# A change to a kernel

A Trainium2 kernel in raw Bass. Each change is traced through the code before it is run; then its result is given, and at the end why.

## The inputs

From the reference program:

~~~python
kernel_name = 'mk_gnn_preln_d4_gnn_r8_d6eeb2'
~~~

The reference program's inputs, by name, type and shape:

~~~text
x: float32 [1250, 512]
src: int32 [21250]
dst: int32 [21250]
edge_attr_128: float32 [21250, 128]
edge_weight: float32 [21250]
edge_weight1: float32 [21250, 1]
L0_gnn_W_self: float32 [512, 512]
L0_gnn_W_neigh: float32 [512, 512]
L0_gnn_bias: float32 [512]
L0_gnn_gamma: float32 [512]
L0_gnn_beta: float32 [512]
L1_gnn_W1: float32 [512, 256]
L1_gnn_b1: float32 [256]
L1_gnn_W2: float32 [256, 512]
L1_gnn_b2: float32 [512]
L2_gnn_W1: float32 [512, 640]
L2_gnn_b1: float32 [512]
L2_gnn_W2: float32 [512, 512]
L2_gnn_b2: float32 [512]
L2_gnn_W_ih: float32 [1536, 512]
L2_gnn_W_hh: float32 [1536, 512]
L2_gnn_b_ih: float32 [1536]
L2_gnn_b_hh: float32 [1536]
L2_gnn_gamma: float32 [512]
L2_gnn_beta: float32 [512]
L2_gnn_run_mean: float32 [512]
L2_gnn_run_var: float32 [512]
L3_gnn_W: float32 [512, 512]
L3_gnn_b: float32 [512]
~~~

## The kernel

This version passes the check below. Parts that the changes do not touch are left out, as marked.

~~~python
from contextlib import ExitStack
from itertools import islice
import concourse.bass as bass
from concourse import mybir
ACT = mybir.ActivationFunctionType
ALU = mybir.AluOpType
AX = mybir.AxisListType
F32 = mybir.dt.float32
F32R = mybir.dt.float32r
BF16 = mybir.dt.bfloat16
I32 = mybir.dt.int32
N = 1250
E = 21250
D = 512
HID = 256
NB = 10
ROW = 17
TR = 7
TE = TR * ROW
NW = 313
GW = [125, 125, 73]
GN = [125, 125, 63]
LB = 125
LT = 18
LCAP = LT * 128
# ... lines 26 to 32 stand in the diff
    def wait(self, *after):
        for t in after:
            if t is None:
                continue
            if isinstance(t, list):
                self.wait(*t)
                continue
            sem, value = t
            if self.seen.get(sem.name, 0) < value:
                self.seen[sem.name] = value
                self.ops.append(lambda e, sem=sem, value=value: e.wait_ge(sem, value))
    def do(self, fn, *after):
        self.wait(*after)
        self.n += 1
        self.ops.append(lambda e: fn(e).then_inc(self.sem, 1))
        return (self.sem, self.n)
    def quiet(self, fn, *after):
        self.wait(*after)
        self.ops.append(fn)
    def last(self):
        return (self.sem, self.n)
    def flag(self, cell, *after):
        self.wait(*after)
        def fn(e):
            self.reg = e.alloc_register("flag_" + self.sem.name)
            e.reg_load(self.reg, cell)
        self.ops.append(fn)
    def note(self):
        self.n += 1
        self.ops.append(lambda e: e.sem_inc(self.sem, 1))
        return (self.sem, self.n)
    def branch(self, fn):
        def op(e):
            with e.If_ne(self.reg, 0):
                fn(e)
        self.ops.append(op)
    def run(self, e):
        for op in self.ops:
            op(e)
class Slot:
    def __init__(self, sem):
        self.sem, self.n = sem, 0
    def load(self, eng, out, in_, *after):
        eng.wait(*after)
        self.n += 16
        eng.ops.append(lambda e: e.dma_start(out, in_).then_inc(self.sem, 16))
        return (self.sem, self.n)
def rows(b):
    return 128 if b < NB - 1 else N - 128 * (NB - 1)
def got(e, sem, n):
    e.wait_ge(sem, n)
    e.sem_inc(sem, -n)
def chain_ops(e, sem, *fns):
    for fn in fns:
        fn(e).then_inc(sem, 1)
        got(e, sem, 1)
def weave(*gens):
    gens = list(gens)
    while gens:
        for g in list(gens):
            if next(g, gens) is gens:
                gens.remove(g)
def seq(*gens):
    for g in gens:
        yield from g
def gnn(nc, io, out):
    ctx = ExitStack()
    sem = lambda name: ctx.enter_context(nc.semaphore(name))
    BASE = 16512
    def sb(name, shape, dt, off):
        return nc.alloc_sbuf_tensor_at(name, shape, dt, offset=BASE + off)
    slots = {}
    def slot(name):
        if name not in slots:
            slots[name] = Slot(sem("d_" + name))
        return slots[name]
    pe, act, dve, pool, sp = (Engine(sem(n)) for n in ("s_pe", "s_act", "s_dve", "s_pool", "s_sp"))
    off = 0
    def const(name, shape, dt):
        nonlocal off
# ... lines 113 to 130 left out
    OC = const("oc", [128, 320], BF16)
    RC = const("rc", [128, 320], BF16)
    P_WP = off
    WP = const("wp", [128, 6, 320], BF16)
# ... lines 135 to 169 left out
    P_Y = P_HI + 51200
# ... lines 171 to 184 left out
    TMP = [sb(f"tmp{i}", [128, 3, TE], F32, P_Y + 5760 + 1440 * i) for i in range(6)]
    TPI = [sb(f"tpi{i}", [128, 3, TE], I32, P_Y + 14400 + 1440 * i) for i in range(2)]
    WR = sb("wr", [128, 2, 128], F32, P_Y + 17280)
# ... lines 188 to 195 left out
    TWF = [sb(f"twf{i}", [128, 2, TE], F32, P_W1 + 3520 + 960 * i) for i in range(2)]
# ... lines 197 to 248 left out
    GW_ = [[[sb(f"gw{i}{p}{mat}", [128, 4, 384], F32R, at + 6144 * ((0, 1), (3, 2))[p][mat]) for mat in range(2)] for p in range(2)] for i, at in enumerate((P_W, P_HI + 20480))]
# ... lines 250 to 260 left out
    PS = ctx.enter_context(nc.psum_tensor("PS", [128, 4096], F32))
    def bank(b, n=1):
# ... lines 263 to 267 left out
        pool.do(lambda e, t=t: e.memset(t[:, :, :], 1.0))
    c_nh = pool.do(lambda e: e.memset(NHALF[:, :], -0.5))
    for t in (ONE_B, ONE_F, DR):
        pool.do(lambda e, t=t: e.memset(t[:, :], 1.0))
# ... lines 272 to 298 left out
    act.quiet(lambda e: e.activation(WARM[:, :], NHALF[:1, :1], ACT.Copy), c_nh)
# ... lines 300 to 310 left out
    def row_starts():
# ... lines 312 to 316 left out
        t_cmp.append(t)
# ... lines 318 to 335 left out
    def wsplit(m, k):
        t_wh[m][k] = act.do(lambda e: e.activation(WSN[m][0][:, k, :], WRAW[m][:, k, :], ACT.Copy), l_w[m][k])
        t_wl[m][k] = dve.do(lambda e: e.tensor_tensor(WSN[m][1][:, k, :], WRAW[m][:, k, :], WSN[m][0][:, k, :].bitcast(F32), ALU.subtract), t_wh[m][k])
# ... lines 339 to 351 left out
    def ht_hi(l, b, ps, hi, *after):
        n = rows(b)
        src = ps.rearrange("p (k n) -> p k n", k=4)[:, :, :n]
        t_hth[l, b] = act.do(lambda e: e.activation(hi[:, :, :n], src, ACT.Copy), t_tr[l, b], *after)
    def ht_lo(l, b, ps, hi, lo, *after):
        n = rows(b)
        src = ps.rearrange("p (k n) -> p k n", k=4)[:, :, :n]
        t_htl[l, b] = dve.do(lambda e: e.tensor_tensor(lo[:, :, :n], src, hi[:, :, :n].bitcast(F32), ALU.subtract), t_hth[l, b], *after)
    def sg(b, m):
        n = rows(b)
        ps = bank(2 + 2 * m + b % 2)[:n, :]
# ... lines 363 to 372 left out
    def g_hi(b):
        n = rows(b)
        t_gh[b] = act.do(lambda e: e.activation(G[0][:n, b, :], bank(4 + b % 2)[:n, :], ACT.Copy), t_sg[b])
# ... lines 376 to 379 left out
    def g_lo(b):
        n = rows(b)
        t_gl[b] = dve.do(lambda e: e.tensor_tensor(G[1][:n, b, :], bank(4 + b % 2)[:n, :], G[0][:n, b, :].bitcast(F32), ALU.subtract), t_gh[b])
# ... lines 383 to 402 left out
    trans(0, 1, bank(1))
    for g0, g1, n in ((0, 2, 125), (2, 3, GN[2])):
        t_idx = dve.do(lambda e, g0=g0, g1=g1, n=n: e.tensor_scalar(IDX[:n, g0:g1], bank(6)[:n, g0:g1], float(N - TR), 2.0 * ROW, ALU.min, ALU.mult), t_cnt)
    t_offs = dve.do(lambda e: e.tensor_scalar(OFFF[:, :], bank(6)[:1, 8:18], float(ROW), float(E - LCAP), ALU.mult, ALU.min), t_cnt)
    t_offs = dve.do(lambda e: e.tensor_copy(OFFS[:, :], OFFF[:, :]), t_offs)
    l_gi = [None] * 3
    l_gf = [None] * 3
    for g in range(3):
        for t, src, lst, name in ((GI, io["ei"], l_gi, "gi"), (GF, io["ef"], l_gf, "gf")):
            s = slot(f"{name}{g}")
            pool.wait(t_idx)
            s.n += 16
            pool.ops.append(lambda e, g=g, t=t, src=src, s=s: e.indirect_dma_start(
                t[:GN[g], g, :, :].rearrange("p j c -> p (j c)"), None, src.rearrange("r a (c o) -> (r a c) o", o=1),
                bass.IndirectOffsetOnAxis(ap=IDX[:GN[g], g:g + 1], axis=0)).then_inc(s.sem, 16))
            lst[g] = (s.sem, s.n)
    sp.wait(t_offs)
    s_mi = slot("mi")
    for b in range(NB):
        h, r = divmod(b, 5)
        s_mi.n += 32
        def fn(e, b=b, h=h, r=r):
            v = e.value_load(OFFS[0:1, b:b + 1], min_val=0, max_val=E - LCAP)
            for a in range(2):
                e.dma_start(MI[LT * r:LT * (r + 1), h, a, :], io["sd"][a:a + 1, bass.ds(v, LCAP)].rearrange("a (j p) -> (a j) p", p=128)).then_inc(s_mi.sem, 16)
        sp.ops.append(fn)
    l_mi = (s_mi.sem, s_mi.n)
    t_codes = {}
    t_ct = {}
    t_cd = []
    t_pre = {}
    def codes(g):
        n = GN[g]
        src = GI[:n, g, :, 0:ROW]
        dst = GI[:n, g, :, ROW:2 * ROW]
        v = lambda t: t[:n, g, :].rearrange("p (j c) -> p j c", c=ROW)
        dl, u, m, q4, rc, oc = TMP
        qi, pi = TPI
        tw = TWF[g % 2]
        w = [act.do(lambda e, a=a: e.activation(tw[:n, a, :].rearrange("p (j c) -> p j c", c=ROW), GF[:n, g, :, ROW * a:ROW * (a + 1)], ACT.Copy),
                    l_gf[g], t_ct.get(g - 2), t_codes.get(g - 2)) for a in range(2)]
        a = dve.do(lambda e: e.tensor_scalar(v(dl), dst, WCOL[:n, g:g + 1], -1.5, ALU.subtract, ALU.add), l_gi[g], c_io)
        yield
        b = dve.do(lambda e: e.tensor_scalar(v(qi), src, 7, 2, ALU.logical_shift_right, ALU.logical_shift_left))
        yield
        c = dve.do(lambda e: e.tensor_scalar(v(pi), src, 127, None, ALU.bitwise_and))
        yield
        f = dve.do(lambda e: e.tensor_tensor(v(u), v(dl), v(dl), ALU.mult), a)
        yield
        b = dve.do(lambda e: e.tensor_copy(v(q4), v(qi)), b)
        yield
        c = dve.do(lambda e: e.tensor_copy(v(oc), v(pi)), c)
        yield
        b = dve.do(lambda e: e.tensor_tensor(v(rc), v(dl), v(q4), ALU.add), b)
        yield
        d = dve.do(lambda e: e.tensor_scalar(v(m), v(u), 4.0, 1024.0, ALU.is_gt, ALU.mult), f)
        yield
        d = dve.do(lambda e: e.scalar_tensor_tensor(v(rc), v(rc), 1.5, v(m), ALU.add, ALU.add), b, d)
        yield
        f = dve.do(lambda e: e.tensor_scalar(u[:n, g, :], u[:n, g, :], 4.0, 0.0, ALU.is_lt, ALU.add, accum_out=CNT[:n, g:g + 1]), d, c_ms)
        yield
        for x in range(4):
            f = dve.do(lambda e, x=x: e.tensor_scalar(m[:n, g, :], dl[:n, g, :], x - 1.5, 0.0, ALU.is_equal, ALU.add, accum_out=CDEG[:n, g, 0, x:x + 1]), f, d)
            yield
            f = dve.do(lambda e, x=x: e.tensor_tensor_reduce(q4[:n, g, :], m[:n, g, :], tw[:n, 0, :], 1.0, 0.0, ALU.mult, ALU.add, accum_out=CDEG[:n, g, 1, x:x + 1]), f, w)
            yield
        t_cd.append(f)
        t_codes[g] = [f]
        t_pre[g] = [c, d, w]
    def codes_trans(g):
        n = GN[g]
        oc, rc, tw, ps = TMP[5], TMP[4], TWF[g % 2], bank(6 + g % 2)
        free = [t_cnt, t_offs, t_idx] if g == 0 else ([] if g == 1 else t_codes[0])
        for k, t in enumerate((oc[:n, g, :], rc[:n, g, :], tw[:n, 0, :], tw[:n, 1, :])):
            fn = lambda e, k=k, t=t: e.transpose(ps[:TE, 128 * k:128 * k + n], t, IDENT[:n, :n])
            if k < 3:
                pe.quiet(fn, t_pre[g], c_id, free)
            else:
                t_ct[g] = pe.do(fn)
    def codes_evac(g):
# ... lines 483 to 496 stand in the diff
        y = dve.do(lambda e: e.tensor_tensor(WP[:TE, 4:6, cols], WR[:TE, :, :n], WP[:TE, 2:4, cols], ALU.subtract), y)
        yield
        t_codes[g].append(y)
    t_c2 = {}
    def codes2():
        t_c2["m"] = dve.do(lambda e: e.tensor_copy(MF[:90, :, :, :], MI[:90, :, :, :]), l_mi)
        yield
    def codes2_trans():
        a = t_c2["m"]
        for a2 in range(2):
            for h in range(2):
                fn = lambda e, a2=a2, h=h: e.transpose(bank(7)[:, 256 * a2 + 90 * h:256 * a2 + 90 * h + 90], MF[:90, h, a2, :], IDENT[:90, :90])
                if (a2, h) == (1, 1):
                    t_c2["t"] = pe.do(fn, a, t_codes[1])
                else:
                    pe.quiet(fn, a, t_codes[1])
    def codes2_evac():
        ps = bank(7)
        x = dve.do(lambda e: e.tensor_copy(SIDX[:, :], ps[:, 0:180]), t_c2["t"])
        yield
        y = dve.do(lambda e: e.tensor_tensor(DLF[:, :], ps[:, 256:436], TBASE[:, :], ALU.subtract), t_c2["t"], c_io)
        yield
        z = dve.do(lambda e: e.tensor_copy(SDL[:, :], DLF[:, :]), y)
        yield
        u = dve.do(lambda e: e.tensor_tensor(DLF[:, :], DLF[:, :], DLF[:, :], ALU.mult), z)
        yield
        u = dve.do(lambda e: e.tensor_scalar(DLF[:, :], DLF[:, :], 62.5 * 62.5, 0.0, ALU.is_lt, ALU.add, accum_out=CNT[:, 3:4]), u)
        yield
        t_c2["c"] = [u, x, y, z]
    def flag():
        c = dve.do(lambda e: e.tensor_reduce(CNT[:, 4:5], CNT[:, 0:3], AX.X, ALU.add), t_codes[2], c_ms)
        p = pe.do(lambda e: e.matmul(bank(7)[:1, 500:502], ONE_F[:, :], CNT[:, 3:5], start=True, stop=True), t_c2["c"], c)
        yield
        f = dve.do(lambda e: e.tensor_scalar(CNT[0:1, 5:7], bank(7)[:1, 500:502], float(E), None, ALU.not_equal), p)
        yield
        f = dve.do(lambda e: e.tensor_tensor(CNT[0:1, 7:8], CNT[0:1, 5:6], CNT[0:1, 6:7], ALU.max), f)
        yield
        t_c2["flag"] = dve.do(lambda e: e.tensor_copy(FLAG[:, :], CNT[0:1, 7:8]), f)
        yield
    degd = nc.dram_tensor("deg_scratch", [2, 128 * NB], F32).ap()
    t_deg = {}
    def degrees():
        for g in range(3):
            l = slot("degd").load(sp, degd[:, 0:4 * NW].rearrange("m (w l) -> w m l", l=4)[125 * g:125 * g + GN[g]], CDEG[:GN[g], g, :, :], t_cd)
        for m in range(2):
            slot("deg").load(sp, DR[NB * m:NB * m + 9, :], degd[m, 0:1152].rearrange("(b p) -> b p", p=128), l, c_ms)
            t_deg["l"] = slot("deg").load(sp, DR[NB * m + 9:NB * m + 10, 0:N - 1152], degd[m:m + 1, 1152:N])
    def degrees_evac():
        t = pe.do(lambda e: e.transpose(bank(0)[:, 0:2 * NB], DR[:, :], IDENT[:2 * NB, :2 * NB]), t_deg["l"], t_hth[0, 8], t_htl[0, 8])
        t_deg["l"] = dve.do(lambda e: e.tensor_copy(DEG[:, :, :], bank(0)[:, 0:2 * NB].rearrange("p (m b) -> p m b", m=2)), t)
        yield
    def dinv1():
        c, w = DEG[:, 0, :], DEG[:, 1, :]
        t = dve.do(lambda e: e.tensor_scalar(RDEG[:, :], c, 1.0, None, ALU.max), t_deg["l"])
        yield
        a = dve.do(lambda e: e.tensor_scalar(w, w, 1.0, None, ALU.add), t_deg["l"])
        yield
        t_deg["r"] = dve.do(lambda e: e.reciprocal(RDEG[:, :], RDEG[:, :]), t)
        yield
        m = dve.do(lambda e: e.tensor_scalar(DMASK[:, :], w, 0.0, None, ALU.is_gt), a)
        yield
        a = dve.do(lambda e: e.tensor_tensor(DTMP[:, :], w, DMASK[:, :], ALU.mult), m)
        yield
        a = dve.do(lambda e: e.tensor_tensor(DTMP[:, :], DTMP[:, :], DMASK[:, :], ALU.subtract), a)
        yield
        a = dve.do(lambda e: e.tensor_scalar(DTMP[:, :], DTMP[:, :], 1.0, None, ALU.add), a)
        yield
        t_deg["p"] = rsqrt(DTMP[:, :], DINV[:, :], a)
    def dinv2():
        t_deg["d"] = dve.do(lambda e: e.tensor_tensor(DINV[:, :], DINV[:, :], DMASK[:, :], ALU.mult), t_deg["p"])
        yield
        yield
    def batch(i, k):
        w0 = 32 * i + 4 * k
        return w0 // 4, w0, min(4, NW - w0)
    NK = [8] * (NB - 1) + [7]
    quarters = [[(i, k) for k in (2 * q, 2 * q + 1) if k < NK[i]] for i in range(NB) for q in range(4)]
    t_oh = {}
    t_build = {}
    def onehots(i, k):
# ... lines 577 to 580 left out
        need = t_codes[min(2, (w0 + nw - 1) // 125)]
        a = dve.do(lambda e: e.tensor_tensor(r[:TE, :, 0, :nw], IO_R[:TE, :, :nw], RC[:TE, sl].unsqueeze(1).to_broadcast([TE, 40, nw]), ALU.is_equal), free, need, c_io)
        yield
        b = dve.do(lambda e: e.tensor_tensor(o[:TE, :, :nw], IO_O[:TE, :, :nw], OC[:TE, sl].unsqueeze(1).to_broadcast([TE, 128, nw]), ALU.is_equal), free)
        yield
        eng = pool if k in (0, 3, 6) else dve
        c = eng.do(lambda e: e.tensor_tensor(r[:TE, :, 1:7, :nw], r[:TE, :, 0:1, :nw].to_broadcast([TE, 40, 6, nw]),
                                             WP[:TE, :, sl].unsqueeze(1).to_broadcast([TE, 40, 6, nw]), ALU.mult), a, free, need)
# ... lines 589 to 599 left out
    def build(i, k):
        x, w0, nw = batch(i, k)
        o, r = OH[x % 4], RR[x % 4]
        ps = pair(x)[:, 512 * (x % 2):512 * (x % 2 + 1)]
        pe.wait(t_oh[x], t_ev.get(pair_before(x)))
        if x == 0:
            pe.wait(t_c2["flag"], t_codes[2])
        if x == 2 * FIRST:
            pe.wait(t_gh[9], t_gl[9], t_gh[8], t_gl[8])
        for j in range(nw):
            c = 128 * j
            for n, (lo, hi, k0, k1) in enumerate(((0, 120, 0, 3), (40, 120, 3, 5), (40, 120, 5, 7))):
                fn = lambda e, j=j, lo=c + lo, hi=c + hi, k0=k0, k1=k1, n=n: e.matmul(
                    ps[:, lo:hi], o[:TE, :, j], r[:TE, :, k0:k1, j].rearrange("p a k -> p k a"), start=(n == 0), stop=(n == 2))
# ... lines 614 to 617 left out
    def evac(i, k):
# ... lines 619 to 623 left out
        for m, (dst, after) in enumerate(((C[i % 2][:, :, :], [t_prw.get(i - 2)]),
# ... lines 625 to 628 left out
            t_ev[x] = act.do(lambda e, d=d, s=s: e.activation(d, s, ACT.Copy), t_build[x], *after)
# ... lines 630 to 647 left out
    def no_codes(e):
        e.memset(RC[:, :], 2000.0).then_inc(q_v, 1)
# ... lines 650 to 685 left out
    def general1_dve(e):
# ... lines 687 to 689 left out
        for m in range(3):
            chain_ops(e, q_v, lambda e: e.memset(SB[:, :], 0.0))
            with e.Fori(0, NB):
                e.memset(SQ[:, :, :], 0.0).then_inc(q_oh, 1)
                with e.Fori(0, SN):
                    got(e, q_ld, 32 if m == 0 else 48)
                    w = SWF[:, 2:3] if m == 0 else SWT[:, 0:1]
                    chain_ops(
# ... lines 698 to 701 left out
                        lambda e: e.tensor_tensor(SWT[:, 1:2], SDI[:, 1, 0:1], SB[:SE, :], ALU.subtract),
# ... lines 703 to 711 left out
                for ps, cols in acc(128 * NB):
                    chain_ops(e, q_v, lambda e: e.tensor_copy(flat[:, cols], ps))
# ... lines 714 to 732 left out
    def general1_pe(e):
        flat = SQ[:, :, :].rearrange("p q d -> p (q d)")
        def spread(start, stop):
            got(e, q_oh, 1)
            for ps, cols in acc(128 * NB):
                t = e.matmul(ps, SO[:, :], flat[:, cols], start=start, stop=stop)
# ... lines 739 to 801 left out
    def w1_split():
        l_w1 = slot("w1raw").load(sp, W1RAW[:, :, :], io["L1_W1"].rearrange("(k p) o -> p k o", p=128), t_codes[2], t_c2["c"])
        t_w1.append(act.do(lambda e: e.activation(W1P[0][:, :, :], W1RAW[:, :, :], ACT.Copy), l_w1))
        t_w1.append(pool.do(lambda e: e.tensor_tensor(W1P[1][:, :, :], W1RAW[:, :, :], W1P[0][:, :, :].bitcast(F32), ALU.subtract), t_w1[0]))
    meta = metadata()
    for b in range(NB):
# ... lines 808 to 819 left out
        weave(sg_lo(b), *([ln0_stats((2 * b + 4, 2 * b + 5))] if b < 3 else []), islice(meta, META if b else 0) if b < NB - 3 else meta)
# ... lines 821 to 858 left out
        ps = bank(2 + i % 2)
# ... lines 860 to 906 left out
        ps = bank(1)[:n, 0:HID]
# ... lines 908 to 918 left out
    def y_hi(j):
        n = rows(j)
        t_yh[j] = act.do(lambda e: e.activation(Y[0][:n, j, :], bank(1)[:n, 0:HID], ACT.Copy, scale=DINV[:n, j:j + 1]), t_y[j], t_deg["d"])
    def y_lo(j):
        n = rows(j)
        t_yl[j] = dve.do(lambda e: e.scalar_tensor_tensor(Y[1][:n, j, :], bank(1)[:n, 0:HID], DINV[:n, j:j + 1], Y[0][:n, j, :].bitcast(F32), ALU.mult, ALU.subtract), t_yh[j])
# ... lines 925 to 937 left out
    for s, batches in enumerate(quarters):
# ... lines 939 to 952 left out
        if q == 0 and i >= 2:
            other.append(l0_sum(i - 2))
        if q == 1 and i >= 2:
            other.append(rstd(1, i - 2))
        if q == 1 and i >= 1:
            add_beta(i - 1)
        if q == 2 and i >= 2:
            other.append(l0_norm(i - 2))
        if q == 2 and i >= 3:
            other.append(lo2(i - 3))
        if q == 3 and i >= 2:
            other.append(rstd(2, i - 2))
# ... lines 965 to 967 left out
        if q == 0 and i >= 4:
            other.append(y_lo(i - 4))
# ... lines 970 to 979 left out
    def a_hi(d):
        t_ah[d] = act.do(lambda e: e.activation(AHI[:, d, :, :], AW[:, d, :, :], ACT.Copy), t_self[d], t_all[d], t_ms9, t_prw[NB - 2 if d == NB - 2 else NB - 1])
    def a_lo(d, eng):
        t_al[d] = eng.do(lambda e: e.tensor_tensor(ALO[:, d, :, :], AW[:, d, :, :], AHI[:, d, :, :].bitcast(F32), ALU.subtract), t_ah[d])
# ... lines 984 to 988 left out
        ps = bank(2 + d // 2)[:n, HID * (d % 2):HID * (d % 2 + 1)]
# ... lines 990 to 998 left out
    def conv1(d):
# ... lines 1000 to 1006 left out
        t_xh[d] = act.do(lambda e: e.activation(X1S[0][:n, d, :], XF[i][:n, :], ACT.Copy), t, l_st[8], l_st[9], built)
        t_xl[d] = dve.do(lambda e: e.tensor_tensor(X1S[1][:n, d, :], XF[i][:n, :], X1S[0][:n, d, :].bitcast(F32), ALU.subtract), t_xh[d])
# ... lines 1009 to 1083 left out
    t_pk = dve.do(lambda e: e.tensor_tensor(PK[:, 12:16], PV[:, 28:32], PK[:, 12:16], ALU.subtract), t)
    t_w2p = [act.do(lambda e: e.activation(W2P[0][:, :, :], W2RAW[:, :, :], ACT.Copy), l_w2, t_y[8], t_y[9])]
    t_w2p.append(pool.do(lambda e: e.tensor_tensor(W2P[1][:, :, :], W2RAW[:, :, :], W2P[0][:, :, :].bitcast(F32), ALU.subtract), t_w2p[0]))
# ... lines 1087 to 1113 left out
    def p2_hi(c):
        for f, h, _, ps in p2_parts(c):
            t_agh[c, f] = act.do(lambda e, h=h, ps=ps: e.activation(h, ps, ACT.Copy), t_p2[c, f], t_p1[9])
    def p2_lo(c):
        for f, h, l, ps in p2_parts(c):
            t_agl[c, f] = dve.do(lambda e, h=h, l=l, ps=ps: e.tensor_tensor(l, ps, h.bitcast(F32), ALU.subtract), t_agh[c, f], t_p1[9])
# ... lines 1120 to 1123 left out
        ps = bank(4 + b % 2)[:n, :]
# ... lines 1125 to 1172 left out
        ps = bank(b % 2)
# ... lines 1174 to 1178 left out
    def p_prod(b):
        n = rows(b)
        ps = bank(6 + b % 2)[:n, :]
# ... lines 1182 to 1188 left out
        t_pb[b] = act.do(lambda e: e.activation(PB[b % 2][:n, :], ps, ACT.Copy), t_p[b], l_pd.get(b - 2), p2)
# ... lines 1190 to 1224 left out
    def va_split(k):
        t_va[0].append(act.do(lambda e: e.activation(VA[0][:, k, :], VARAW[:, k, :], ACT.Copy), l_va, p2))
        t_va[1].append(pool.do(lambda e: e.tensor_tensor(VA[1][:, k, :], VARAW[:, k, :], VA[0][:, k, :].bitcast(F32), ALU.subtract), t_va[0][k]))
# ... lines 1228 to 1231 left out
    t_v1 = t_v1 + [act.do(lambda e: e.activation(V1K[:, :], V1S[:, :], ACT.Copy), l_v1, p2)]
    t_v1.append(dve.do(lambda e: e.tensor_tensor(V1K[32:33, :], V1S[32:33, :], V1K[32:33, :].bitcast(F32), ALU.subtract), t_v1[-1]))
    t_vb = [act.do(lambda e: e.activation(VB[0][:, :], VBRAW[:, :], ACT.Copy), l_vb, p2)]
    t_vb.append(pool.do(lambda e: e.tensor_tensor(VB[1][:, :], VBRAW[:, :], VB[0][:, :].bitcast(F32), ALU.subtract), t_vb[0]))
# ... lines 1236 to 1245 left out
    def k_rows():
# ... lines 1247 to 1253 left out
        t_k.append(dve.do(lambda e: e.tensor_tensor(DK[64:65, :N], DKS[64:65, :N], DK[64:65, :N].bitcast(F32), ALU.subtract), a))
        yield
        t_k.append(dve.do(lambda e: e.tensor_tensor(B2K[32:33, :], B2S[32:33, :], B2K[32:33, :].bitcast(F32), ALU.subtract), b))
        yield
    def v2_split(k):
        t_v2[0].append(act.do(lambda e: e.activation(V2[0][:, k, :], V2RAW[:, k, :], ACT.Copy), l_v2, t_k))
        t_v2[1].append(pool.do(lambda e: e.tensor_tensor(V2[1][:, k, :], V2RAW[:, k, :], V2[0][:, k, :].bitcast(F32), ALU.subtract), t_v2[0][k]))
# ... lines 1261 to 1264 left out
    def load_ea(c):
# ... lines 1266 to 1274 left out
        sp.ops.append(fn)
        l_ea[c] = (s.sem, s.n)
    def ea_split(u):
        raw = EAR[u // 3 % 3][:, 2 * (u % 3):2 * (u % 3) + 2, :]
        hi, lo = EA[u % 4]
        t_ea[u] = act.do(lambda e: e.activation(hi[:, :, :], raw, ACT.Copy), l_ea[u // 3], t_z.get(u - 4), p2)
        t_eal[u] = (pool if u % 2 == 0 else dve).do(lambda e: e.tensor_tensor(lo[:, :, :], raw, hi[:, :, :].bitcast(F32), ALU.subtract), t_ea[u])
# ... lines 1282 to 1294 left out
    def gather(u):
        i, before = zslot(u)
# ... lines 1297 to 1301 left out
        for h in range(2):
            s.n += 16
            pool.ops.append(lambda e, h=h: e.indirect_dma_start(
# ... lines 1305 to 1322 left out
    def z_add(u):
        z = ZP[zslot(u)[0]][:, :, :].rearrange("p h n -> p (h n)")
        if added(u):
            t_zp[u] = act.do(lambda e: e.activation(z, zbank(u), ACT.Copy), t_z[u], t_zl.get(zslot(u)[1]), t_tr[3, 8], t_tr[3, 9], t_hadd[8], t_hadd[9], t_vb, t_v1, t_ss[9], [l_pd[8], l_pd[9]] if u < 8 else None)
# ... lines 1327 to 1331 left out
    def z_lo(k):
        u = order[k]
        t_zl[u] = dve.do(lambda e: e.scalar_tensor_tensor(ZSL[k % 2][:, :, :], ZP[zslot(u)[0]][:, :, :], 0.0, ZSH[k % 3][:, :, :].bitcast(F32), ALU.max, ALU.subtract),
# ... lines 1335 to 1339 left out
        ps = bank(4 + b % 2)[:LB, :]
# ... lines 1341 to 1356 left out
    def t_out(b):
        t_ts[b] = act.do(lambda e: e.activation(TS[b % 2][:LB, :], bank(4 + b % 2)[:LB, :], ACT.Copy), t_scb[b], t_tt.get(b - 2), t_p[9])
# ... lines 1359 to 1361 left out
        ps = bank(4 + b % 2)
# ... lines 1363 to 1368 left out
    def tt_hi(b):
        hi = TT[0][:, :, LB * (b % 2):LB * (b % 2 + 1)]
        t_tth[b] = act.do(lambda e: e.activation(hi, tview(b), ACT.Copy), t_tt[b], t_ag.get(b // 2 - 1), t_tpad)
    def tt_lo(b):
        hi, lo = (TT[p][:, :, LB * (b % 2):LB * (b % 2 + 1)] for p in range(2))
        t_ttl[b] = dve.do(lambda e: e.tensor_tensor(lo, tview(b), hi.bitcast(F32), ALU.subtract), t_tth[b], t_ag.get(b // 2 - 1))
        yield
    def agg(j, m):
        ps = bank(6 + m // 2)[:, 256 * (m % 2):256 * (m % 2 + 1)]
# ... lines 1378 to 1387 left out
    def agg_hi(j):
        src = bank(6, 2).rearrange("p (m n) -> p m n", m=4)[:, :, :2 * LB]
        dst = AGT[0][:, :, 2 * LB * j:2 * LB * (j + 1)]
        t_agth[j] = act.do(lambda e: e.activation(dst, src, ACT.Copy), t_ag[j], t_apad)
    def agg_lo(j):
        src = bank(6, 2).rearrange("p (m n) -> p m n", m=4)[:, :, :2 * LB]
        dst, hi = (AGT[p][:, :, 2 * LB * j:2 * LB * (j + 1)] for p in (1, 0))
        t_agtl[j] = dve.do(lambda e: e.tensor_tensor(dst, src, hi.bitcast(F32), ALU.subtract), t_agth[j], t_apad)
# ... lines 1396 to 1407 left out
    def gw_split(m, *pieces):
        t_gwh.setdefault(m, {}), t_gwl.setdefault(m, {})
        for i in pieces or range(8):
# ... lines 1411 to 1421 left out
            t_gwh[m][i] = act.do(lambda e, raw=raw, h=h: e.activation(h, raw, ACT.Copy), l_gw[m] if m else l_gw[0][i], after)
            eng = pool if m or mat else dve
            t_gwl[m][i] = eng.do(lambda e, raw=raw, h=h, l=l: e.tensor_tensor(l, raw, h.bitcast(F32), ALU.subtract), t_gwh[m][i], after)
# ... lines 1425 to 1460 left out
    def gru(m, c):
# ... lines 1462 to 1466 left out
        after = [t_gd[q], t_gt[q]] if q else [t_sc[NU - 1], t_z[NU - 1], t_v2, list(t_gwh[0].values()), list(t_gwl[0].values())]
# ... lines 1468 to 1475 left out
        t = dve.do(lambda e: e.tensor_tensor(DD, HH, T, ALU.subtract), t_gn[m, c], t_hh[m, c], after)
# ... lines 1477 to 1494 left out
        ps = bank(4 * ((3 * m + c) % 2))
# ... lines 1496 to 1546 left out
    def general2_dve(e):
# ... lines 1548 to 1551 left out
        for g in range(2):
            e.memset(UO[:, :, :], 0.0).then_inc(q_oh, 1)
            with e.Fori(0, SN):
                got(e, q_z, 1)
                chain_ops(
# ... lines 1557 to 1559 left out
                    lambda e: e.tensor_scalar(UF[:, 0:1], UI[:, 1:2], float(62 + 5 * LB * g), None, ALU.subtract),
# ... lines 1561 to 1614 left out
    def consume(k):
        nonlocal rows_made, l_x3
        at = lambda x, *fns: later.setdefault(k + x, []).extend(fns)
# ... lines 1618 to 1620 left out
        if 0 <= v < NU and scatter(v):
            b = order[v] // UB
            at(1, lambda: t_out(b), lambda: fix_t(b))
            at(3, lambda: t_trans(b))
            at(4, lambda: tt_hi(b))
            at(5, lambda: weave(tt_lo(b)))
            if b % 2:
                for m in range(4):
                    at(6 + m, lambda m=m: agg(b // 2, m))
                at(10, lambda: agg_hi(b // 2))
                at(11, lambda: weave(agg_lo(b // 2)))
# ... lines 1632 to 1675 left out
    def w3_split():
        l_w3 = slot("w3raw").load(sp, W3RAW[:, :, :], io["L3_WT"].rearrange("(k p) o -> p k o", p=128), list(t_gwh[3].values()), list(t_gwl[3].values()))
        for k in range(4):
            t_w3[0].append(act.do(lambda e, k=k: e.activation(W3[0][:, k, :], W3RAW[:, k, :], ACT.Copy), l_w3, t_gate[2, 2, 3]))
            t_w3[1].append(pool.do(lambda e, k=k: e.tensor_tensor(W3[1][:, k, :], W3RAW[:, k, :], W3[0][:, k, :].bitcast(F32), ALU.subtract), t_w3[0][k], t_gate[2, 2, 3]))
# ... lines 1681 to 1683 left out
    def a1_split(b):
        n = rows(b)
        t_a1h[b] = act.do(lambda e: e.activation(A1[b % 2][0][:, :, :n], A1R[b % 2][:, :, :n], ACT.Copy), l_a1[b], t_o.get(b - 2), t_gate[3, 2, 3])
        t_a1l[b] = pool.do(lambda e: e.tensor_tensor(A1[b % 2][1][:, :, :n], A1R[b % 2][:, :, :n], A1[b % 2][0][:, :, :n].bitcast(F32), ALU.subtract), t_a1h[b], t_o.get(b - 2))
# ... lines 1688 to 1705 left out
        ps = bank(1 + b % 2)
# ... lines 1707 to 1710 left out
    def g3_prod(b):
        n = rows(b)
        ps = bank(3 * (b % 2))[:n, :]
# ... lines 1714 to 1724 left out
        t_g3h[b] = act.do(lambda e: e.activation(G3[0][:n, b, :], ps, ACT.Copy), t_g3[b], t_gate[3, c, 3], t_hh[3, c])
        t_g3l[b] = dve.do(lambda e: e.tensor_tensor(G3[1][:n, b, :], ps, G3[0][:n, b, :].bitcast(F32), ALU.subtract), t_g3h[b])
    def o_prod(b):
        n = rows(b)
        ps = bank(4 + b % 2)[:n, :]
# ... lines 1730 to 1837 left out
~~~

## The check

Each version is built for the chip and then run in the instruction-level simulator with its race detector on. The run must end, and the outputs must be finite and agree with the reference within bounds. A version can fail by a data race, a semaphore race, a deadlock, NaN or inf, wrong values, a read of memory that it has not written, or a refusal by the build. The simulator fills memory that was never written with NaN and refuses most reads of bytes that still belong to an earlier tile.

## Change 1, to the kernel above

~~~diff
--- before.py
+++ after.py
@@ -26,7 +26,7 @@
 SE = 125
 SN = E // SE
 FIRST = 4
-META = 13
+META = 14
 class Engine:
     def __init__(self, sem):
         self.sem, self.n, self.ops, self.seen = sem, 0, [], {}
@@ -483,14 +483,12 @@
         n = GN[g]
         ps = bank(6 + g % 2)
         cols = slice(125 * g, 125 * g + n)
-        dve.do(lambda e: e.tensor_copy(OC[:TE, cols], ps[:TE, 0:n]), t_ct[g])
-        yield
-        dve.do(lambda e: e.tensor_copy(RC[:TE, cols], ps[:TE, 128:128 + n]))
-        yield
+        for t, at in ((OC, 0), (RC, 128)):
+            t_codes[g].append(act.do(lambda e, t=t, at=at: e.activation(t[:TE, cols], ps[:TE, at:at + n], ACT.Copy), t_ct[g]))
         wps = ps[:TE, 256:512].rearrange("p (a n) -> p a n", a=2)[:, :, :n]
-        y = dve.do(lambda e: e.tensor_copy(WP[:TE, 0:2, cols], wps))
-        yield
-        y = dve.do(lambda e: e.tensor_tensor(WR[:TE, :, :n], wps, WP[:TE, 0:2, cols], ALU.subtract), y)
+        y = dve.do(lambda e: e.tensor_copy(WP[:TE, 0:2, cols], wps), t_ct[g])
+        yield
+        y = dve.do(lambda e: e.tensor_tensor(WR[:TE, :, :n], wps, WP[:TE, 0:2, cols], ALU.subtract), y, t_codes.get(g - 1))
         yield
         y = dve.do(lambda e: e.tensor_copy(WP[:TE, 2:4, cols], WR[:TE, :, :n]), y)
         yield
~~~

### Trace

1. Hunks in order.
 - `META = 14`: the number of steps that `islice(meta, META if b else 0)` takes per block.
 - `codes_evac`: OC and RC evacuation from bank 6 + g%2 moves from VectorE to two ScalarE Copy activations, with tokens appended to `t_codes[g]`. Two yields go.
 - The `WP[:TE, 0:2, cols]` copy now waits on `t_ct[g]`.
 - The WR subtract gains `t_codes.get(g - 1)`.

2. Operands. ScalarE reads fp32 PSUM `ps[:119, 0:125]` and `ps[:119, 128:253]`, and writes bf16 SBUF `OC[:119, cols]` and `RC[:119, cols]`. ScalarE may read PSUM and write SBUF. Columns are 0..124, 125..249 and 250..312, inside 320. The lambda binds `t` and `at`, while `cols` and `ps` stay fixed within one generator. The values get the same bf16 cast as before.

3. Do readers of OC and RC wait for ScalarE? `need = t_codes[min(2, (w0 + nw - 1) // 125)]` holds `[f, act, act, y]`. Batch 0 needs group 0. Batch w0=124 covers 124..127 and needs group 1, whose higher s_act value also implies group 0's earlier ScalarE writes. The last batch, w0=312, needs group 2. The OC read `b` has no `need`, but it follows `a` on the same VectorE queue, and `a` carried the wait. The Pool multiply reads `r` and WP with `a` and `need`.

4. Who may overwrite the bank under the ScalarE reads? For g=2, `free = t_codes[0]`, which now holds both ScalarE tokens once `codes_evac(0)` has run. Bank 7: `codes2_trans` waits on `t_codes[1]`. The first build has `pe.wait(t_c2["flag"], t_codes[2])`. The flag's reduce waits on `t_codes[2]`, so VectorE is past the ScalarE RC write before `no_codes` could memset RC. These writes are covered, given that `metadata` keeps its order; its body is left out.

5. The removed VectorE copies carried the `t_ct[g]` wait; the first WP copy now carries it, and later operations chain through `y`. WR in group g overwrites what group g-1's last subtract read; that subtract's token is in `t_codes[g-1]`. For g=0, `get(-1)` gives None, which `wait` skips. TWF reuse for g=2 waits on `t_ct[0]`, and OC and RC temporaries are sliced by g.

6. Does ScalarE reading the bank beside VectorE matter? Both the activations and the WP copy wait only on `t_ct[g]`, so they can read the same bank and quadrants together at disjoint columns: 0..252 against 256..511. The Trainium skill's PSUM page says ScalarE-read with VectorE-read on one bank × quadrant raises a collision on the chip. That is a real hardware exposure. In the check it needs a detector that counts two reads as a conflict; as memory accesses, no byte is written by either, and every write of the bank is ordered against both. The printed lines do not settle whether two reads are flagged. It stays the main risk.

7. Deadlock? Each `do` takes tokens already issued by operations appended earlier. The new ScalarE operations wait on a PE transpose appended before them, whose inputs were appended before it. Adding g-1's ScalarE tokens to a VectorE wait also points backwards. No cycle forms. Each `do` adds 1 to its own engine's semaphore and all waits are monotone, so no wait becomes ambiguous.

8. Pace. Blocks 1..6 took 6·13=78 steps and now take 84; block 7 drains the rest. Visible yields: codes 18·3=54; evacuation 6·3=18 before and 4·3=12 now; codes2 1, its evacuation 5, flag 4. That is 82 before and 76 now. Could something later be reached before its token exists? `degrees_evac` indexes `t_hth[0, 8]`. If it sits in `metadata` right after flag, it would now run in block 6 and could raise a missing key. `metadata` and the loop body are left out, as are any other yields, so its position cannot be derived.

9. An initial memset of OC or RC could be unordered with ScalarE, but the printed memset lines name other tensors, and the deciding left-out lines show nothing.

10. Weighing: every write-read and write-write pair visible is ordered. The riskiest new access is the ScalarE read of bank 6 + g%2, closed against overwriting by `t_codes[0]`, `t_codes[1]` and `t_codes[2]` holding its tokens. Two-reader bank sharing comes next as a possible conflict, then the pacing. The forecast is a pass.

Verdict before the run: it passes the check (chance of passing: 69 in 100).

### Result

The version failed with a data race.

~~~text
PsumBankConflict: PSUM bank conflict (core 0): DVE READ(PS) and the earlier Activation READ(PS) both use PSUM bank 6, partitions 0-31, and nothing orders them: the earlier instruction is Activation instruction #35 and engine DVE is only synchronized with Activation instructions through #32.
Prior Instruction I-8736 : ACT Activation out=[dt.bfloat16@rc_60_set:[[320, 119], [1, 125]]] in=[dt.float32@PS_set+3200:[[4096, 119], [1, 125]], 0, 1, 0] func=ActivationFunctionType.Copy  update:S[s_act]++1
Current Instruction I-6491 : DVE TensorCopy wait:S[s_pe]>=15 out=[dt.bfloat16@wp_61_set:[[1920, 119], [320, 2], [1, 125]]] in=[dt.float32@PS_set+3328:[[4096, 119], [128, 2], [1, 125]]]  update:S[s_dve]++1
~~~

## Trying a fix

Step 6 found this fault: Activation instruction #35 reads bank 6 for `OC` or `RC` while the VectorE copy into `WP`, I-6491, waits only for `s_pe` at 15. The copy must also wait for both tokens just appended to `t_codes[g]`; this keeps the ScalarE evacuation.

~~~diff
--- before.py
+++ after.py
@@ -487,5 +487,5 @@
             t_codes[g].append(act.do(lambda e, t=t, at=at: e.activation(t[:TE, cols], ps[:TE, at:at + n], ACT.Copy), t_ct[g]))
         wps = ps[:TE, 256:512].rearrange("p (a n) -> p a n", a=2)[:, :, :n]
-        y = dve.do(lambda e: e.tensor_copy(WP[:TE, 0:2, cols], wps), t_ct[g])
+        y = dve.do(lambda e: e.tensor_copy(WP[:TE, 0:2, cols], wps), t_ct[g], t_codes[g])
         yield
         y = dve.do(lambda e: e.tensor_tensor(WR[:TE, :, :n], wps, WP[:TE, 0:2, cols], ALU.subtract), y, t_codes.get(g - 1))
~~~

Both ScalarE reads now complete before the first VectorE read of the bank, for every group, and the `WR` subtract follows through `y`. The awaited tokens were issued earlier, so no cycle forms. The build evidently found its dictionary keys with `META = 14`. A second conflict from the changed pacing, or one at left-out memsets or bank uses, could still show, but the printed bank waits cover the later writes, so a pass is likely. Chance of passing: 86 in 100.

The patched version passed the check.

The run confirms that the added wait on `t_codes[g]` clears the conflict; the patched version was not run on a chip. The patch cures the fault in all three groups. It gives up the overlap of the `WP` copy with the two ScalarE reads. `t_codes[g]` also holds `f`, an earlier VectorE token that the cure does not need. Nothing that the change set out to do is taken back.

## Why change 1 failed

The rule is in the Trainium skill's PSUM page: two different engines on one bank × quadrant at once collide, reads against reads and disjoint columns included.

Before the change, these evacuation reads all sat on VectorE, whose queue kept them apart. The `WR` subtract also reads `wps`; it follows the `WP` copy through `y`, so the wait placed in front of that copy covers it too.

The page measured ScalarE-read with VectorE-read raising the error on 20/20 executes, with mostly wrong read data. A chip would be harmed if the reads overlap; this kernel was not run there.

The trace in hindsight. Step 6 found the exact pair, cited the skill's rule and called it a real hardware exposure, then set it aside with "The printed lines do not settle whether two reads are flagged". It reasoned that no byte is written by either. The check's list of failures names a data race and does not define it; the result shows that the check also refuses a PSUM bank conflict between two reads. The skill's rule names bank and quadrant, not bytes. With both reads waiting only on `t_ct[g]`, that rule was reason enough to forecast a failure before the run.

Step 6 also omitted the `WR` subtract, the second VectorE reader of `wps`. Step 10 carried the error on: it ranked the overwriting of the bank as the riskiest access, although that was closed, and placed the unclosed pair second.

The counts in step 8 hold (82 before, 76 after, against 78 and 84 steps). Its suspicion about pace was not borne out: the patched version keeps `META = 14` and the same yields, and passes. The token orders in steps 3, 4, 5 and 7 stand.

To carry over. When part of a PSUM bank's evacuation moves from one engine to another, check that every access of that bank × quadrant by a different engine, read or write, is ordered against the moved reads; a shared wait on the producer and disjoint columns do not order them.
